# Group-norm linear attention in raw Bass: statistics products moved to the output ring's PSUM banks, with step order on PE, ACT and Pool reshuffled

A Trainium2 kernel in raw Bass, reviewed for correctness before it was run.

## The reference

~~~python
import numpy as np
import jax
import jax.numpy as jnp
def _softmax(x, axis=-1):
    return jax.nn.softmax(x, axis=axis)
def _gelu(x):
    return jax.nn.gelu(x, approximate=True)
def _silu(x):
    return jax.nn.silu(x)
def _sigmoid(x):
    return jax.nn.sigmoid(x)
def _layernorm(x, axis=-1, eps=1e-5):
    m = jnp.mean(x, axis=axis, keepdims=True)
    v = jnp.var(x, axis=axis, keepdims=True)
    return (x - m) / jnp.sqrt(v + eps)
def _scatter_add(tgt, idx, src, axis=0):
    return tgt.at[idx].add(src)
def _segment_sum(src, seg, n):
    return jax.ops.segment_sum(src, seg, n)
kernel_name = 'mk_conv_preact_d1_conv_nchw512_98533f'
def setup_inputs(seed: int = 0):
    np.random.seed(seed)
    _w = jnp.asarray
    def _rec_inputs():
        import jax
        import jax.numpy as jnp
        _gk = jax.random.key(seed)
        x = -0.000125 + 0.9999 * jax.random.normal(jax.random.fold_in(_gk, 1), (16, 512, 64, 64), jnp.float32)
        return x
    x = _rec_inputs()
    def _L0_conv_setup():
        import jax, jax.numpy as jnp
        import numpy as np
        B, C, H, W = (16, 512, 64, 64)
        D = C // 8
        key = jax.random.key(seed)
        ks = jax.random.split(key, 8)
        s = 0.02
        x = jax.random.normal(ks[0], (B, C, H, W), dtype=jnp.float32)
        Wq = jax.random.normal(ks[1], (D, C), dtype=jnp.float32) * s
        bq = jnp.zeros((D,), dtype=jnp.float32)
        Wk = jax.random.normal(ks[2], (D, C), dtype=jnp.float32) * s
        bk = jnp.zeros((D,), dtype=jnp.float32)
        Wv = jax.random.normal(ks[3], (C, C), dtype=jnp.float32) * s
        bv = jnp.zeros((C,), dtype=jnp.float32)
        gamma = jnp.full((1,), 0.5, dtype=jnp.float32)
        return {'x': x, 'Wq': Wq, 'bq': bq, 'Wk': Wk, 'bk': bk, 'Wv': Wv, 'bv': bv, 'gamma': gamma}
    _L0_conv_all = _L0_conv_setup()
    _L0_conv_in = {k: v for k, v in _L0_conv_all.items() if k in ('Wq', 'bq', 'Wk', 'bk', 'Wv', 'bv', 'gamma', )}
    del _L0_conv_all
    return {
        "x": x,
        "L0_conv_Wq": _L0_conv_in["Wq"],
        "L0_conv_bq": _L0_conv_in["bq"],
        "L0_conv_Wk": _L0_conv_in["Wk"],
        "L0_conv_bk": _L0_conv_in["bk"],
        "L0_conv_Wv": _L0_conv_in["Wv"],
        "L0_conv_bv": _L0_conv_in["bv"],
        "L0_conv_gamma": _L0_conv_in["gamma"],
    }
def reference(x, L0_conv_Wq, L0_conv_bq, L0_conv_Wk, L0_conv_bk, L0_conv_Wv, L0_conv_bv, L0_conv_gamma):
    import jax
    import jax.numpy as jnp
    def _L0_conv_ref(x, Wq, bq, Wk, bk, Wv, bv, gamma):
        import jax, jax.numpy as jnp
        import numpy as np
        B, C, H, W = (16, 512, 64, 64)
        D = C // 8
        b, c, h, w = x.shape
        n = h * w
        xf = x.reshape(b, c, n)
        q = jnp.einsum('bcn,dc->bdn', xf, Wq) + bq[None, :, None]
        k = jnp.einsum('bcn,dc->bdn', xf, Wk) + bk[None, :, None]
        v = jnp.einsum('bcn,oc->bon', xf, Wv) + bv[None, :, None]
        vk = jnp.einsum('bcn,bdn->bcd', v, k)
        out = jnp.einsum('bcd,bdn->bcn', vk, q)
        out = out.reshape(b, c, h, w)
        return gamma * out + x
    def _gn(v, G=32, eps=1e-5):
        B_, C_, H_, W_ = v.shape
        g = v.reshape(B_, G, C_ // G, H_, W_)
        m = jnp.mean(g, axis=(2, 3, 4), keepdims=True)
        s = jnp.var(g, axis=(2, 3, 4), keepdims=True)
        return ((g - m) / jnp.sqrt(s + eps)).reshape(v.shape)
    def _ln_c(v, eps=1e-6):
        m = jnp.mean(v, axis=1, keepdims=True)
        s = jnp.var(v, axis=1, keepdims=True)
        return (v - m) / jnp.sqrt(s + eps)
    def _ln_t(v, eps=1e-5):
        m = jnp.mean(v, axis=-1, keepdims=True)
        s = jnp.var(v, axis=-1, keepdims=True)
        return (v - m) / jnp.sqrt(s + eps)
    def _to_tokens(v):
        B_, C_, H_, W_ = v.shape
        return v.reshape(B_, C_, H_ * W_).transpose(0, 2, 1)
    def _from_tokens(t, like):
        B_, C_, H_, W_ = like.shape
        return t.transpose(0, 2, 1).reshape(B_, C_, H_, W_)
    x = x + _L0_conv_ref(_gn(x), L0_conv_Wq, L0_conv_bq, L0_conv_Wk, L0_conv_bk, L0_conv_Wv, L0_conv_bv, L0_conv_gamma)
    return x
_drawn_inputs = setup_inputs
def setup_inputs(seed=0):
    import zlib
    import numpy as np
    out = dict(_drawn_inputs(seed))
    spreads = {'L0_conv_bq': (0.0, 0.1), 'L0_conv_bk': (0.0, 0.1), 'L0_conv_bv': (0.0, 0.1)}
    factors = {}
    for name, (base, spread) in spreads.items():
        noise = np.random.default_rng([zlib.crc32(name.encode()), seed]).standard_normal(out[name].shape)
        drawn = base * np.exp(spread * noise) if base else spread * noise
        out[name] = jnp.asarray(drawn.astype(out[name].dtype))
    for name, factor in factors.items():
        out[name] = (out[name] * factor).astype(out[name].dtype)
    return out
~~~

## The kernel before

This version passed the check below.

~~~python
import concourse.bass as bass
from concourse import mybir
from contextlib import ExitStack
def bass_groupnorm_linear_attention(
    nc: bass.Bass,
    x: bass.AP,
    Wq: bass.AP,
    bq: bass.AP,
    Wk: bass.AP,
    bk: bass.AP,
    Wv: bass.AP,
    bv: bass.AP,
    gamma: bass.AP,
    out: bass.AP,
):
    f32, f32r = mybir.dt.float32, mybir.dt.float32r
    ALU = mybir.AluOpType
    ACT = mybir.ActivationFunctionType
    P = 128
    IMAGES, C, HEIGHT, WIDTH = x.shape
    N = HEIGHT * WIDTH
    D = Wq.shape[0]
    CC = C // P
    TN = 512
    TILES = N // TN
    CHUNKS = TN // P
    STEPS = TILES * CHUNKS
    GROUP = C // 32
    EPS = 1e-5
    Q_OWN = 4
    LAG = CHUNKS
    assert 2 * D == P and CC == CHUNKS and IMAGES % 2 == 0
    STEP_SUM = LAG // 2
    STEP_J = STEP_SUM + 1
    STEP_VK = STEP_SUM + 2
    STEP_OUT = STEP_SUM + 3
    UNITS = TILES * CC
    PART = 2
    PARTS = UNITS // PART
    LOAD_LAG = 2
    UNITS_AT = [0] * STEPS
    left = UNITS
    for s in range(STEP_OUT, STEPS):
        UNITS_AT[s] = min(2, left)
        left -= UNITS_AT[s]
    UNITS_BEFORE = [sum(UNITS_AT[:s]) for s in range(STEPS + 1)]
    PROJECT_AT = [[] for _ in range(STEPS)]
    for n in range(UNITS):
        PROJECT_AT[max(n // 2, n - 2)].append((n // CC, n % CC))
    TILE_OUT_AT = {}
    for s in range(STEPS):
        for t, c in PROJECT_AT[s]:
            if c == CC - 1:
                TILE_OUT_AT[s + 1] = t
    SUM_AT = [[2 * s - LAG, 2 * s - LAG + 1] if s < LAG // 2 else [s - LAG] if s >= LAG else []
              for s in range(STEPS)]
    STEP_STATS = STEP_OUT + 5
    STEP_SCALE = STEPS - 4
    STEP_KSUM = 2 * CHUNKS
    KSUM_TILES = sum(s <= STEP_KSUM for s in TILE_OUT_AT)
    STAT_PRODUCTS = 4
    STAT_PRODUCT_AT = {STEP_SCALE: 0, STEP_SCALE + 1: 1}
    OWN_PRODUCT_AT = {0: 2, STEP_KSUM: 3}
    STATS_AT = [[] for _ in range(STEPS)]
    for n in range(TILES * CC):
        STATS_AT[STEP_STATS + n * (STEP_SCALE - STEP_STATS) // UNITS].append((n // CC, n % CC))
    first_left = STEP_SCALE - CC
    RESIDUAL_AT = [[s - CC] if CC <= s < STEP_SCALE else [] for s in range(STEPS)]
    for n in range(first_left, UNITS):
        RESIDUAL_AT[(n - first_left) // 2].append(n - UNITS)
    BY_DVE, BY_POOL = range(2)
    LOW_BY = [BY_POOL if s % 2 else BY_DVE for s in range(STEPS)]
    RING_SMALL = 2
    RING = RING_SMALL + UNITS
    x_v = x.rearrange("b (c p) h w -> b p c (h w)", p=P)
    out_v = out.rearrange("b (c p) h w -> b p c (h w)", p=P)
    ctx = ExitStack()
    with ctx:
        def sb(name, shape, dt=f32):
            return ctx.enter_context(nc.sbuf_tensor(name, shape, dt))
        def pb(name, shape, dt=f32):
            return ctx.enter_context(nc.psum_tensor(name, shape, dt))
        def sem(name):
            return ctx.enter_context(nc.semaphore(name))
        X = [sb(f"X{i}", [P, CC, N]) for i in range(2)]
        q_own = [sb(f"q_own{i}", [P, Q_OWN, TN], f32r) for i in range(2)]
        q_shared = sb("q_shared", [P, TILES - Q_OWN, TN], f32r)
        xT_hi = sb("xT_hi", [P, CHUNKS, C], f32r)
        xT_lo = sb("xT_lo", [P, CHUNKS, C], f32r)
        xT_whole = sb("xT_whole", [P, C])
        kT_hl = [sb(f"kT_hl{i}", [P, CHUNKS, P], f32r) for i in range(2)]
        k_row = sb("k_row", [P, TN])
        k_nat = k_row[D:P, :]
        bv_row = k_row[0:1, 0:C]
        W_raw = sb("W_raw", [P, CC, P])
        W_fold = [sb(f"W_fold{i}", [P, CC, P]) for i in range(2)]
        WvT = sb("WvT", [P, CC, C])
        ST = sb("ST", [P, C])
        ksum_beta = sb("ksum_beta", [P, CC, P])
        SC = ST[:, :].rearrange("p (c j) -> p c j", j=P)
        VK_hi = sb("VK_hi", [P, C], f32r)
        VK_lo = sb("VK_lo", [P, C], f32r)
        identity = sb("identity", [P, P])
        fold_halves = sb("fold_halves", [P, P])
        group_mean = sb("group_mean", [P, P])
        all_n = sb("all_n", [P, P])
        bn = sb("bn", [P, CC, TILES, 6])
        mv = sb("mv", [P, CC, 2])
        dev = sb("dev", [P, CC])
        e2 = sb("e2", [P, CC])
        gvar = sb("gvar", [P, CC])
        dev2 = sb("dev2", [P, CC])
        minus_half = sb("minus_half", [P, CC])
        beta_mean = sb("beta_mean", [P, CC, 2])
        b_raw = sb("b_raw", [P, 1])
        gamma_col = sb("gamma_col", [P, 1])
        kmean = sb("kmean", [P, 1])
        ksum_rows = sb("ksum_rows", [P, P])
        neg_mean = [sb(f"neg_mean{i}", [P, CC]) for i in range(2)]
        scale_a = [sb(f"scale_a{i}", [P, CC]) for i in range(2)]
        scale_a1 = [sb(f"scale_a1{i}", [P, CC]) for i in range(2)]
        beta = [sb(f"beta{i}", [P, CC]) for i in range(2)]
        b_fold = [sb(f"b_fold{i}", [P, 1]) for i in range(2)]
        ksum_all = [sb(f"ksum_all{i}", [P, P]) for i in range(2)]
        Wv_nat = X[1][:, 0, 0:CC * C].rearrange("p (o c) -> p o c", c=C)
        W_nat = X[1][:, 1, 0:C]
        ps_qk = [pb(f"ps_qk{i}", [P, TN]) for i in range(2)]
        ps_xT = [pb(f"ps_xT{i}", [P, C]) for i in range(2)]
        ps_kT = pb("ps_kT", [P, TN])
        ps_S = pb("ps_S", [P, C])
        ps_ring = [pb(f"ps_ring{i}", [P, TN]) for i in range(2)]
        s_weights = sem("s_weights")
        s_x = [[sem(f"s_x{i}_{r}") for r in range(PARTS)] for i in range(2)]
        s_y = [sem(f"s_y{r}") for r in range(PARTS)]
        s_const0 = sem("s_const0")
        s_const = sem("s_const")
        s_wt = sem("s_wt")
        s_wc = sem("s_wc")
        s_bn = sem("s_bn")
        s_mean = sem("s_mean")
        s_stat = sem("s_stat")
        s_sprod = sem("s_sprod")
        s_taken = sem("s_taken")
        s_fold = sem("s_fold")
        s_proj = sem("s_proj")
        s_xT = sem("s_xT")
        s_kT = sem("s_kT")
        s_S = sem("s_S")
        s_k = sem("s_k")
        s_qhi = sem("s_qhi")
        s_qlo = sem("s_qlo")
        s_kThi = sem("s_kThi")
        s_kTlo = sem("s_kTlo")
        s_xThi = sem("s_xThi")
        s_xTwhole = sem("s_xTwhole")
        s_xTlo = [sem("s_xTlo_dve"), sem("s_xTlo_pool")]
        s_sum = sem("s_sum")
        s_ring = sem("s_ring")
        s_free = sem("s_free")
        s_res = sem("s_res")
        s_kb = sem("s_kb")
        s_passed = sem("s_passed")
        block = ctx.enter_context(nc.Block())
        def tile_no(p, t):
            return p * TILES + t
        def step_no(p, s):
            return p * STEPS + s
        def settle(eng):
            eng.sem_inc(s_passed, 1)
        def q_tile(parity, t):
            return q_own[parity][:, t, :] if t < Q_OWN else q_shared[:, t - Q_OWN, :]
        def low_no(p, s):
            return p * LOW_BY.count(LOW_BY[s]) + LOW_BY[:s].count(LOW_BY[s])
        def is_int(v):
            return isinstance(v, int)
        def ring_small(p, k):
            return (p - 1) * RING + k
        def ring_out(p, u):
            return ring_small(p, RING_SMALL + u)
        def ring_read(number):
            return number + 3
        STAT = 5
        SMALL = 2
        def periods(eng, period):
            period(0, 0)
            with eng.Fori(0, IMAGES // 2 - 1) as it:
                period(it * 2 + 1, 1)
                period(it * 2 + 2, 0)
            period(IMAGES - 1, 1)
            period(IMAGES, 0)
        def wait_count(eng, s, value):
            if not is_int(value) or value > 0:
                eng.wait_ge(s, value)
        @block.sync
        def _(sp):
            sp.dma_start(W_nat[0:D, :], Wq).then_inc(s_weights, 16)
            sp.dma_start(W_nat[D:P, :], Wk).then_inc(s_weights, 16)
            sp.dma_start(Wv_nat, Wv.rearrange("(o p) c -> p o c", p=P)).then_inc(s_weights, 16)
            with nc.allow_non_contiguous_dma(reason="one bias per partition"):
                sp.dma_start(b_raw[0:D, :], bq.rearrange("(p a) -> p a", a=1)).then_inc(s_weights, 16)
                sp.dma_start(b_raw[D:P, :], bk.rearrange("(p a) -> p a", a=1)).then_inc(s_weights, 16)
                sp.dma_start(gamma_col[:, :], gamma.rearrange("(a n) -> a n", a=1).to_broadcast([P, 1]))\
                    .then_inc(s_weights, 16)
            sp.dma_start(bv_row, bv.rearrange("(a n) -> a n", a=1)).then_inc(s_weights, 16)
            def part(array, r):
                t, c = r * PART // CC, r * PART % CC
                return array[:, c:c + PART, t * TN:(t + 1) * TN]
            def load(p, buffer, r):
                sp.dma_start(part(X[buffer], r), part(x_v[p], r)).then_inc(s_x[buffer][r], 16)
            for r in range(PARTS):
                load(0, 0, r)
            sp.wait_ge(s_wc, CC + 1)
            for r in range(PARTS):
                load(1, 1, r)
            def period(p, parity):
                if is_int(p) and p == 0:
                    return
                other = 1 - parity
                loads = not (is_int(p) and p >= IMAGES - 1)
                for r in range(PARTS + LOAD_LAG):
                    if r < PARTS:
                        sp.wait_ge(s_free, ring_read(ring_out(p, (r + 1) * PART - 1)))
                        sp.dma_start(part(out_v[p - 1], r), part(X[other], r)).then_inc(s_y[r], 16)
                    if loads and r >= LOAD_LAG:
                        sp.wait_ge(s_y[r - LOAD_LAG], p * 16)
                        load(p + 1, other, r - LOAD_LAG)
            periods(sp, period)
            for r in range(PARTS):
                sp.wait_ge(s_y[r], IMAGES * 16)
        @block.gpsimd
        def _(pool):
            nc.gpsimd.memset(identity[:, :], 0.0).then_inc(s_const0, 1)
            nc.gpsimd.memset(group_mean[:, :], 1.0 / GROUP).then_inc(s_const0, 1)
            nc.gpsimd.memset(all_n[:, :], float(N)).then_inc(s_const0, 1)
            nc.gpsimd.memset(minus_half[:, :], -0.5).then_inc(s_const0, 1)
            pool.wait_ge(s_const0, 4)
            nc.gpsimd.affine_select(out=identity[:, :], in_=identity[:, :], compare_op=ALU.not_equal, fill=1.0,
                                    base=0, pattern=[[-1, P]], channel_multiplier=1).then_inc(s_const, 1)
            gm = group_mean[:, :].rearrange("p (g c) -> p g c", c=GROUP)
            nc.gpsimd.affine_select(out=gm, in_=gm, compare_op=ALU.is_ge, fill=0.0, base=0,
                                    pattern=[[-GROUP, P // GROUP], [0, GROUP]], channel_multiplier=1)\
                .then_inc(s_const0, 1)
            pool.wait_ge(s_const0, 5)
            nc.gpsimd.affine_select(out=gm, in_=gm, compare_op=ALU.is_ge, fill=0.0, base=GROUP - 1,
                                    pattern=[[GROUP, P // GROUP], [0, GROUP]], channel_multiplier=-1)\
                .then_inc(s_const, 1)
            def chain(ins, value):
                ins.then_inc(s_stat, 1)
                pool.wait_ge(s_stat, value)
                settle(pool)
            def deviations(p, parity):
                pool.wait_ge(s_taken, p * STAT + 1)
                chain(nc.gpsimd.tensor_tensor(dev[:, :], mv[:, :, 0], neg_mean[parity][:, :], ALU.add), p * STAT + 1)
                chain(nc.gpsimd.tensor_tensor(dev2[:, :], dev[:, :], dev[:, :], ALU.mult), p * STAT + 2)
                nc.gpsimd.tensor_tensor(e2[:, :], dev2[:, :], mv[:, :, 1], ALU.add).then_inc(s_stat, 1)
            def scales(p, parity):
                a = scale_a[parity][:, :]
                pool.wait_ge(s_taken, p * STAT + 2)
                chain(nc.gpsimd.tensor_tensor(a, gvar[:, :], minus_half[:, :], ALU.pow), p * STAT + 4)
                for c in range(CC):
                    nc.gpsimd.tensor_scalar(W_fold[parity][:, c, :], W_raw[:, c, :], scale_a[parity][:, c:c + 1],
                                            1.0, ALU.mult, ALU.mult).then_inc(s_fold, 1)
                nc.gpsimd.tensor_tensor(beta[parity][:, :], a, neg_mean[parity][:, :], ALU.mult)
                nc.gpsimd.tensor_tensor(beta_mean[:, :, 0], a, neg_mean[parity][:, :], ALU.mult)
                nc.gpsimd.tensor_tensor(beta_mean[:, :, 1], a, dev[:, :], ALU.mult)
                chain(nc.gpsimd.tensor_scalar(scale_a1[parity][:, :], a, 1.0, 1.0, ALU.mult, ALU.add),
                      p * STAT + 5)
            def residual(p, parity, t, c):
                if c == 0:
                    pool.wait_ge(s_proj, tile_no(p, t) + 1)
                    pool.wait_ge(s_xT, step_no(p, (t + 1) * CHUNKS))
                    settle(pool)
                xs = X[parity][:, c, t * TN:(t + 1) * TN]
                nc.gpsimd.tensor_scalar(xs, xs, scale_a1[parity][:, c:c + 1], beta[parity][:, c:c + 1],
                                        ALU.mult, ALU.add).then_inc(s_res, 1)
            def products_ksum_beta(p, parity):
                pool.wait_ge(s_taken, p * STAT + 5)
                if not (is_int(p) and p == 0):
                    pool.wait_ge(s_free, ring_read(ring_small(p, 0)))
                settle(pool)
                for c in range(CC):
                    nc.gpsimd.tensor_scalar(ksum_beta[:, c, :], ksum_all[parity][:, :], beta[parity][:, c:c + 1],
                                            1.0, ALU.mult, ALU.mult).then_inc(s_kb, 1)
            def xT_low(p, s):
                pool.wait_ge(s_xTwhole, low_no(p, s) + 1)
                j = s % CHUNKS
                nc.gpsimd.tensor_tensor(xT_lo[:, j, :], xT_whole[:, :], xT_hi[:, j, :].bitcast(f32),
                                        ALU.subtract).then_inc(s_xTlo[BY_POOL], 1)
            def period(p, parity):
                if is_int(p) and p == IMAGES:
                    for n in [n for at in RESIDUAL_AT for n in at if n < 0]:
                        residual(p - 1, 1 - parity, TILES + n // CC, n % CC)
                    return
                for s in range(STEPS):
                    if not (is_int(p) and p == IMAGES - 1):
                        if s == STEP_SCALE:
                            deviations(p + 1, 1 - parity)
                        if s == STEP_SCALE + 1:
                            scales(p + 1, 1 - parity)
                    if s == STEP_KSUM + 4:
                        products_ksum_beta(p, parity)
                    for n in RESIDUAL_AT[s]:
                        if n >= 0:
                            residual(p, parity, n // CC, n % CC)
                        elif not (is_int(p) and p == 0):
                            residual(p - 1, 1 - parity, TILES + n // CC, n % CC)
                    if LOW_BY[s] == BY_POOL:
                        xT_low(p, s)
            pool.wait_ge(s_wc, 1)
            deviations(0, 0)
            scales(0, 0)
            periods(pool, period)
        @block.scalar
        def _(act):
            act.wait_ge(s_weights, 16 * 7)
            def tile_out(p, parity, t):
                n = tile_no(p, t)
                bank = ps_qk[t % 2]
                if t == 0:
                    act.wait_ge(s_taken, p * STAT + 3)
                act.wait_ge(s_proj, n + 1)
                wait_count(act, s_kT, n)
                nc.scalar.activation(k_nat, bank[D:P, :], ACT.Identity, bias=b_fold[parity][D:P, :]).then_inc(s_k, 1)
                if t >= Q_OWN and not (is_int(p) and p == 0):
                    act.wait_ge(s_ring, ring_out(p, (t + 1) * CC))
                nc.scalar.activation(q_tile(parity, t)[0:D, :], bank[0:D, :], ACT.Identity,
                                     bias=b_fold[parity][0:D, :]).then_inc(s_qhi, 1)
            def kT_high(p, t):
                n = tile_no(p, t)
                act.wait_ge(s_kT, n + 1)
                wait_count(act, s_S, (n - 1) * CHUNKS)
                nc.scalar.activation(kT_hl[t % 2][:, :, 0:D], ps_kT[:, 0:CHUNKS * D].rearrange("p (j d) -> p j d", d=D),
                                     ACT.Copy).then_inc(s_kThi, 1)
            def xT_high(p, s):
                g = step_no(p, s)
                act.wait_ge(s_xT, g + 1)
                wait_count(act, s_S, g - LAG + 1)
                nc.scalar.activation(xT_hi[:, s % CHUNKS, :], ps_xT[s % 2][:, :], ACT.Copy).then_inc(s_xThi, 1)
            def xT_for_pool(p, s):
                if LOW_BY[s] == BY_POOL:
                    wait_count(act, s_xTlo[BY_POOL], low_no(p, s))
                    nc.scalar.activation(xT_whole[:, :], ps_xT[s % 2][:, :], ACT.Copy).then_inc(s_xTwhole, 1)
            def statistics_taken(p, parity, k):
                act.wait_ge(s_sprod, p * STAT_PRODUCTS + k + 1)
                if k == 0:
                    nc.scalar.activation(neg_mean[parity][:, :], ps_kT[:, 0:CC], ACT.Copy, scale=-1.0)\
                        .then_inc(s_taken, 1)
                if k == 1:
                    nc.scalar.activation(gvar[:, :], ps_kT[:, 0:CC], ACT.Copy, bias=EPS).then_inc(s_taken, 1)
                if k == 2:
                    nc.scalar.activation(b_fold[parity][:, :], ps_kT[:, 0:1], ACT.Identity, bias=b_raw[:, :])
                    nc.scalar.activation(kmean[:, :], ps_kT[:, 1:2], ACT.Identity, bias=b_raw[:, :])\
                        .then_inc(s_taken, 1)
                    act.wait_ge(s_taken, p * STAT + 3)
                    nc.scalar.activation(ksum_rows[:, :], fold_halves[:, :], ACT.Copy, scale=kmean[:, :])\
                        .then_inc(s_taken, 1)
                if k == 3:
                    nc.scalar.activation(ksum_all[parity][:, :], ps_kT[:, 0:P], ACT.Copy).then_inc(s_taken, 1)
            def period(p, parity):
                tail = is_int(p) and p == IMAGES
                last = is_int(p) and p == IMAGES - 1
                for s in range(0 if tail else STEPS):
                    if s + 1 in TILE_OUT_AT:
                        tile_out(p, parity, TILE_OUT_AT[s + 1])
                    if s in TILE_OUT_AT:
                        kT_high(p, TILE_OUT_AT[s])
                    xT_high(p, s)
                    if not last and s in STAT_PRODUCT_AT:
                        statistics_taken(p + 1, 1 - parity, STAT_PRODUCT_AT[s])
                    xT_for_pool(p, s)
                    if s in OWN_PRODUCT_AT:
                        statistics_taken(p, parity, OWN_PRODUCT_AT[s])
            for k in range(2):
                statistics_taken(0, 0, k)
            periods(act, period)
        @block.tensor
        def _(pe):
            def ring(number, k, parts):
                wait_count(pe, s_free, ring_read(number - 2))
                bank = ps_ring[k % 2]
                for columns, lhsT, rhs, start, stop in parts:
                    last = nc.tensor.matmul(bank[:, columns], lhsT, rhs, start=start, stop=stop)
                last.then_inc(s_ring, 1)
            pe.wait_ge(s_const, 2)
            pe.wait_ge(s_weights, 16 * 7)
            for c in range(CC):
                last = nc.tensor.transpose(ps_xT[0][:, c * P:(c + 1) * P], W_nat[:, c * P:(c + 1) * P],
                                           identity[:, :])
            last.then_inc(s_wt, 1)
            for c in range(CC):
                wait_count(pe, s_wc, c)
                for o in range(CC):
                    last = nc.tensor.transpose(ps_xT[(c + 1) % 2][:, o * P:(o + 1) * P],
                                               Wv_nat[:, o, c * P:(c + 1) * P], identity[:, :])
                last.then_inc(s_wt, 1)
            pe.wait_ge(s_wc, CC + 1)
            def project(p, parity, t, c):
                if c == 0:
                    n = tile_no(p, t)
                    wait_count(pe, s_k, n - 1)
                    wait_count(pe, s_qlo, n - 1)
                if t == 0:
                    pe.wait_ge(s_fold, p * CC + c + 1)
                mm = nc.tensor.matmul(ps_qk[t % 2][:, :], W_fold[parity][:, c, :],
                                      X[parity][:, c, t * TN:(t + 1) * TN], start=(c == 0), stop=(c == CC - 1))
                if c == CC - 1:
                    mm.then_inc(s_proj, 1)
            def transpose_x(p, parity, s):
                if s >= 2 or not (is_int(p) and p == 0):
                    before = (p, s - 2) if s >= 2 else (p - 1, STEPS + s - 2)
                    pe.wait_ge(s_xTwhole if LOW_BY[before[1]] == BY_POOL else s_xTlo[BY_DVE], low_no(*before) + 1)
                for c in range(CC):
                    last = nc.tensor.transpose(ps_xT[s % 2][:, c * P:(c + 1) * P],
                                               X[parity][:, c, s * P:(s + 1) * P], identity[:, :])
                last.then_inc(s_xT, 1)
            def transpose_k(p, t):
                n = tile_no(p, t)
                pe.wait_ge(s_k, n + 1)
                wait_count(pe, s_kTlo, n)
                if t == 0:
                    pe.wait_ge(s_taken, p * STAT + 3)
                if t == KSUM_TILES:
                    pe.wait_ge(s_taken, p * STAT + 5)
                if t == TILES - 1 and not (is_int(p) and p == IMAGES - 1):
                    pe.wait_ge(s_taken, (p + 1) * STAT + 2)
                settle(pe)
                for j in range(CHUNKS):
                    last = nc.tensor.transpose(ps_kT[:, j * D:(j + 1) * D], k_nat[:, j * P:(j + 1) * P],
                                               identity[D:P, D:P])
                last.then_inc(s_kT, 1)
            def x_kT(p, s):
                t, j = s // CHUNKS, s % CHUNKS
                if j == 0:
                    pe.wait_ge(s_kTlo, tile_no(p, t) + 1)
                if s == 0:
                    wait_count(pe, s_sum, (p - 1) * SMALL + 1)
                pe.wait_ge(s_xTlo[LOW_BY[s]], low_no(p, s) + 1)
                nc.tensor.matmul(ps_S[:, :], kT_hl[t % 2][:, j, :], xT_hi[:, j, :], start=(s == 0), stop=False)
                nc.tensor.matmul(ps_S[:, :], kT_hl[t % 2][:, j, :], xT_lo[:, j, :], start=False,
                                 stop=(s == STEPS - 1)).then_inc(s_S, 1)
            def output_unit(p, other, u):
                t, c = u // CC, u % CC
                if u == 0:
                    pe.wait_ge(s_free, ring_read(ring_small(p, 1)))
                    pe.wait_ge(s_qlo, p * TILES)
                q = q_tile(other, t)
                everything = slice(0, TN)
                ring(ring_out(p, u), u, [(everything, VK_hi[:, c * P:(c + 1) * P], q, True, False),
                                      (everything, VK_lo[:, c * P:(c + 1) * P], q, False, True)])
            def statistics_product(p, k, tiles):
                wait_count(pe, s_kTlo, tiles)
                if k == 0:
                    pe.wait_ge(s_mean, p + 1)
                    last = nc.tensor.matmul(ps_kT[:, 0:CC], group_mean[:, :], mv[:, :, 0], start=True, stop=True)
                if k == 1:
                    pe.wait_ge(s_stat, p * STAT + 3)
                    pe.wait_ge(s_taken, p * STAT + 1)
                    last = nc.tensor.matmul(ps_kT[:, 0:CC], group_mean[:, :], e2[:, :], start=True, stop=True)
                if k == 2:
                    pe.wait_ge(s_stat, p * STAT + 5)
                    pe.wait_ge(s_taken, p * STAT + 2)
                    for c in range(CC):
                        last = nc.tensor.matmul(ps_kT[:, 0:2], W_raw[:, c, :], beta_mean[:, c, :],
                                                start=(c == 0), stop=(c == CC - 1))
                if k == 3:
                    pe.wait_ge(s_taken, p * STAT + 4)
                    last = nc.tensor.matmul(ps_kT[:, 0:P], all_n[D:P, :], ksum_rows[D:P, :], start=True, stop=True)
                last.then_inc(s_sprod, 1)
            def period(p, parity):
                tail = is_int(p) and p == IMAGES
                first = is_int(p) and p == 0
                last = is_int(p) and p == IMAGES - 1
                other = 1 - parity
                for s in range(STEPS):
                    if not tail:
                        for tile, chunk in PROJECT_AT[s]:
                            project(p, parity, tile, chunk)
                        transpose_x(p, parity, s)
                    if s == STEP_J and not first:
                        pe.wait_ge(s_sum, (p - 1) * SMALL + 1)
                        ring(ring_small(p, 0), 0, [(slice(c * P, (c + 1) * P), ST[:, c * P:(c + 1) * P],
                                                 fold_halves[:, :], True, True) for c in range(CC)])
                    if s == STEP_VK and not first:
                        pe.wait_ge(s_free, ring_read(ring_small(p, 0)))
                        ring(ring_small(p, 1), 1,
                             [(slice(0, C), SC[:, c, :], WvT[:, c, :], c == 0, False) for c in range(CC)]
                             + [(slice(0, C), ksum_all[other][0:1, :], bv_row, False, True)])
                    if not first:
                        for u in range(UNITS_BEFORE[s], UNITS_BEFORE[s + 1])[:1]:
                            output_unit(p, other, u)
                    if not tail and s in TILE_OUT_AT:
                        transpose_k(p, TILE_OUT_AT[s])
                    for step in SUM_AT[s]:
                        if step < 0 and not first:
                            x_kT(p - 1, STEPS + step)
                        if step >= 0 and not tail:
                            x_kT(p, step)
                    if not first:
                        for u in range(UNITS_BEFORE[s], UNITS_BEFORE[s + 1])[1:]:
                            output_unit(p, other, u)
                    if not tail and not last and s in STAT_PRODUCT_AT:
                        statistics_product(p + 1, STAT_PRODUCT_AT[s],
                                           tile_no(p, sum(out <= s for out in TILE_OUT_AT)))
                    if not tail and s in OWN_PRODUCT_AT:
                        statistics_product(p, OWN_PRODUCT_AT[s],
                                           tile_no(p, sum(out <= s for out in TILE_OUT_AT)))
            for k in range(2):
                statistics_product(0, k, 0)
            periods(pe, period)
        @block.vector
        def _(dve):
            dve.wait_ge(s_const, 2)
            for h in range(2):
                nc.vector.tensor_tensor(fold_halves[:, h * D:(h + 1) * D], identity[:, 0:D], identity[:, D:P],
                                        ALU.add).then_inc(s_free, 1)
            dve.wait_ge(s_wt, 1)
            nc.vector.tensor_copy(W_raw[:, :, :].rearrange("p c j -> p (c j)"), ps_xT[0][:, :]).then_inc(s_wc, 1)
            for c in range(CC):
                dve.wait_ge(s_wt, c + 2)
                nc.vector.tensor_copy(WvT[:, c, :], ps_xT[(c + 1) % 2][:, :]).then_inc(s_wc, 1)
            def tile_stats(p, buffer, t, c):
                if c % PART == 0:
                    dve.wait_ge(s_x[buffer][(t * CC + c) // PART], (p - buffer + 2) * 8)
                nc.vector.bn_stats(bn[:, c, t, :], X[buffer][:, c, t * TN:(t + 1) * TN]).then_inc(s_bn, 1)
            def taken(number, k):
                dve.wait_ge(s_ring, number + 1)
                return ps_ring[k % 2]
            def means(p):
                dve.wait_ge(s_bn, (p + 1) * TILES * CC)
                settle(dve)
                for c in range(CC):
                    last = nc.vector.bn_aggr(mv[:, c, :], bn[:, c, :, :].rearrange("p t k -> p (t k)"))
                last.then_inc(s_mean, 1)
            def q_low(p, parity, t):
                q = q_tile(parity, t)
                dve.wait_ge(s_qhi, tile_no(p, t) + 1)
                nc.vector.scalar_tensor_tensor(out=q[D:P, :], in0=ps_qk[t % 2][0:D, :],
                                               scalar=b_fold[parity][0:D, :],
                                               in1=q[0:D, :].bitcast(f32),
                                               op0=ALU.add, op1=ALU.subtract).then_inc(s_qlo, 1)
            def kT_low(p, t):
                dve.wait_ge(s_kThi, tile_no(p, t) + 1)
                nc.vector.tensor_tensor(kT_hl[t % 2][:, :, D:P],
                                        ps_kT[:, 0:CHUNKS * D].rearrange("p (j d) -> p j d", d=D),
                                        kT_hl[t % 2][:, :, 0:D].bitcast(f32), ALU.subtract).then_inc(s_kTlo, 1)
            def xT_low(p, s):
                j = s % CHUNKS
                dve.wait_ge(s_xThi, step_no(p, s) + 1)
                nc.vector.tensor_tensor(xT_lo[:, j, :], ps_xT[s % 2][:, :], xT_hi[:, j, :].bitcast(f32),
                                        ALU.subtract).then_inc(s_xTlo[BY_DVE], 1)
            def gather_sum(p):
                dve.wait_ge(s_S, p * STEPS)
                nc.vector.tensor_copy(ST[:, :], ps_S[:, :]).then_inc(s_sum, 1)
            def normalise_sum(p, other):
                bank = taken(ring_small(p, 0), 0)
                dve.wait_ge(s_kb, p * CC)
                for c in range(CC):
                    last = nc.vector.scalar_tensor_tensor(out=SC[:, c, :], in0=bank[:, c * P:(c + 1) * P],
                                                          scalar=scale_a[other][:, c:c + 1],
                                                          in1=ksum_beta[:, c, :], op0=ALU.mult, op1=ALU.add)
                last.then_inc(s_free, 1)
            def split_vk(p):
                bank = taken(ring_small(p, 1), 1)
                nc.vector.tensor_scalar(VK_hi[:, :], bank[:, :], gamma_col[:, :], None, ALU.mult)\
                    .then_inc(s_sum, 1)
                dve.wait_ge(s_sum, p * SMALL)
                nc.vector.scalar_tensor_tensor(out=VK_lo[:, :], in0=bank[:, :], scalar=gamma_col[:, :],
                                               in1=VK_hi[:, :].bitcast(f32), op0=ALU.mult, op1=ALU.subtract)\
                    .then_inc(s_free, 1)
            def result(p, other, u):
                t, c = u // CC, u % CC
                bank = taken(ring_out(p, u), u)
                dve.wait_ge(s_res, ((p - 1) * TILES + t) * CC + c + 1)
                y = X[other][:, c, t * TN:(t + 1) * TN]
                nc.vector.tensor_tensor(y, bank[:, :], y, ALU.add).then_inc(s_free, 1)
            def period(p, parity):
                tail = is_int(p) and p == IMAGES
                first = is_int(p) and p == 0
                last = is_int(p) and p == IMAGES - 1
                other = 1 - parity
                for s in range(STEPS):
                    if s == STEP_SUM and not first:
                        gather_sum(p)
                    if s in TILE_OUT_AT and not tail:
                        q_low(p, parity, TILE_OUT_AT[s])
                        kT_low(p, TILE_OUT_AT[s])
                    if not first:
                        if s == STEP_J:
                            normalise_sum(p, other)
                        if s == STEP_VK:
                            split_vk(p)
                        for u in range(UNITS_BEFORE[s], UNITS_BEFORE[s + 1]):
                            result(p, other, u)
                    if not tail:
                        if LOW_BY[s] == BY_DVE:
                            xT_low(p, s)
                        if not last:
                            for tile, chunk in STATS_AT[s]:
                                tile_stats(p + 1, other, tile, chunk)
                            if s == STEP_SCALE - 1:
                                means(p + 1)
            dve.wait_ge(s_weights, 16 * 7)
            for t in range(TILES):
                for c in range(CC):
                    tile_stats(0, 0, t, c)
            means(0)
            periods(dve, period)
_INS = ['x', 'L0_conv_Wq', 'L0_conv_bq', 'L0_conv_Wk', 'L0_conv_bk', 'L0_conv_Wv', 'L0_conv_bv', 'L0_conv_gamma']
def kernel(**inputs):
    import numpy as _np
    import concourse.bacc as _bacc
    from concourse import mybir as _mybir
    from concourse.bass_utils import run_bass_kernel_spmd as _run
    nc = _bacc.Bacc("TRN2", target_bir_lowering=False, num_devices=1)
    arrays, args = {}, []
    for name in _INS:
        a = _np.ascontiguousarray(inputs[name])
        arrays[f"in_{name}_dram"] = a
        args.append(nc.dram_tensor(f"in_{name}_dram", a.shape, _mybir.dt.from_np(a.dtype), kind="ExternalInput").ap())
    shape, dtype = inputs['x'].shape, _mybir.dt.from_np(_np.dtype('float32'))
    args.append(nc.dram_tensor("out_0_dram", shape, dtype, kind="ExternalOutput").ap())
    bass_groupnorm_linear_attention(nc, *args)
    r = _run(nc, [arrays], core_ids=[0])
    return r.results[0]["out_0_dram"]
~~~

## The change

The per-image statistics products (mean, variance, folded bias) leave `ps_kT` and use the two `ps_ring` banks, which stand idle between the last output unit of one image and the first small product of the next. The transposes of k then no longer wait on the statistics. At the period boundary the left-over x·kᵀ sums and the first x transpose now run before the projection that needs the folded weights, and the high half of q is split off after the x copy. The VK and first output products start on the operand that is ready first, and two more low-part subtractions per image go from the Vector engine to Pool.

~~~diff
--- before.py
+++ after.py
@@ -58,19 +58,18 @@
     STEP_SCALE = STEPS - 4
     STEP_KSUM = 2 * CHUNKS
     KSUM_TILES = sum(s <= STEP_KSUM for s in TILE_OUT_AT)
     STAT_PRODUCTS = 4
-    STAT_PRODUCT_AT = {STEP_SCALE: 0, STEP_SCALE + 1: 1}
-    OWN_PRODUCT_AT = {0: 2, STEP_KSUM: 3}
     STATS_AT = [[] for _ in range(STEPS)]
     for n in range(TILES * CC):
         STATS_AT[STEP_STATS + n * (STEP_SCALE - STEP_STATS) // UNITS].append((n // CC, n % CC))
     first_left = STEP_SCALE - CC
     RESIDUAL_AT = [[s - CC] if CC <= s < STEP_SCALE else [] for s in range(STEPS)]
     for n in range(first_left, UNITS):
         RESIDUAL_AT[(n - first_left) // 2].append(n - UNITS)
     BY_DVE, BY_POOL = range(2)
-    LOW_BY = [BY_POOL if s % 2 else BY_DVE for s in range(STEPS)]
+    POOL_TOO = [3 * CHUNKS, 4 * CHUNKS]
+    LOW_BY = [BY_POOL if s % 2 or s in POOL_TOO else BY_DVE for s in range(STEPS)]
     RING_SMALL = 2
     RING = RING_SMALL + UNITS
     x_v = x.rearrange("b (c p) h w -> b p c (h w)", p=P)
     out_v = out.rearrange("b (c p) h w -> b p c (h w)", p=P)
@@ -292,11 +291,11 @@
                         residual(p - 1, 1 - parity, TILES + n // CC, n % CC)
                     return
                 for s in range(STEPS):
                     if not (is_int(p) and p == IMAGES - 1):
-                        if s == STEP_SCALE:
+                        if s == STEP_SCALE + 1:
                             deviations(p + 1, 1 - parity)
-                        if s == STEP_SCALE + 1:
+                        if s == STEP_SCALE + 2:
                             scales(p + 1, 1 - parity)
                     if s == STEP_KSUM + 4:
                         products_ksum_beta(p, parity)
                     for n in RESIDUAL_AT[s]:
@@ -312,19 +311,19 @@
             periods(pool, period)
         @block.scalar
         def _(act):
             act.wait_ge(s_weights, 16 * 7)
-            def tile_out(p, parity, t):
+            def k_out(p, parity, t):
                 n = tile_no(p, t)
-                bank = ps_qk[t % 2]
                 if t == 0:
                     act.wait_ge(s_taken, p * STAT + 3)
                 act.wait_ge(s_proj, n + 1)
                 wait_count(act, s_kT, n)
-                nc.scalar.activation(k_nat, bank[D:P, :], ACT.Identity, bias=b_fold[parity][D:P, :]).then_inc(s_k, 1)
+                nc.scalar.activation(k_nat, ps_qk[t % 2][D:P, :], ACT.Identity, bias=b_fold[parity][D:P, :]).then_inc(s_k, 1)
+            def q_high(p, parity, t):
                 if t >= Q_OWN and not (is_int(p) and p == 0):
                     act.wait_ge(s_ring, ring_out(p, (t + 1) * CC))
-                nc.scalar.activation(q_tile(parity, t)[0:D, :], bank[0:D, :], ACT.Identity,
+                nc.scalar.activation(q_tile(parity, t)[0:D, :], ps_qk[t % 2][0:D, :], ACT.Identity,
                                      bias=b_fold[parity][0:D, :]).then_inc(s_qhi, 1)
             def kT_high(p, t):
                 n = tile_no(p, t)
                 act.wait_ge(s_kT, n + 1)
@@ -342,15 +341,15 @@
                     nc.scalar.activation(xT_whole[:, :], ps_xT[s % 2][:, :], ACT.Copy).then_inc(s_xTwhole, 1)
             def statistics_taken(p, parity, k):
                 act.wait_ge(s_sprod, p * STAT_PRODUCTS + k + 1)
                 if k == 0:
-                    nc.scalar.activation(neg_mean[parity][:, :], ps_kT[:, 0:CC], ACT.Copy, scale=-1.0)\
+                    nc.scalar.activation(neg_mean[parity][:, :], ps_ring[0][:, 0:CC], ACT.Copy, scale=-1.0)\
                         .then_inc(s_taken, 1)
                 if k == 1:
-                    nc.scalar.activation(gvar[:, :], ps_kT[:, 0:CC], ACT.Copy, bias=EPS).then_inc(s_taken, 1)
+                    nc.scalar.activation(gvar[:, :], ps_ring[1][:, 0:CC], ACT.Copy, bias=EPS).then_inc(s_taken, 1)
                 if k == 2:
-                    nc.scalar.activation(b_fold[parity][:, :], ps_kT[:, 0:1], ACT.Identity, bias=b_raw[:, :])
-                    nc.scalar.activation(kmean[:, :], ps_kT[:, 1:2], ACT.Identity, bias=b_raw[:, :])\
+                    nc.scalar.activation(b_fold[parity][:, :], ps_ring[0][:, 0:1], ACT.Identity, bias=b_raw[:, :])
+                    nc.scalar.activation(kmean[:, :], ps_ring[0][:, 1:2], ACT.Identity, bias=b_raw[:, :])\
                         .then_inc(s_taken, 1)
                     act.wait_ge(s_taken, p * STAT + 3)
                     nc.scalar.activation(ksum_rows[:, :], fold_halves[:, :], ACT.Copy, scale=kmean[:, :])\
                         .then_inc(s_taken, 1)
@@ -360,28 +359,28 @@
                 tail = is_int(p) and p == IMAGES
                 last = is_int(p) and p == IMAGES - 1
                 for s in range(0 if tail else STEPS):
                     if s + 1 in TILE_OUT_AT:
-                        tile_out(p, parity, TILE_OUT_AT[s + 1])
+                        k_out(p, parity, TILE_OUT_AT[s + 1])
+                    if s == STEP_SCALE + 1 and not last:
+                        statistics_taken(p + 1, 1 - parity, 0)
                     if s in TILE_OUT_AT:
                         kT_high(p, TILE_OUT_AT[s])
                     xT_high(p, s)
-                    if not last and s in STAT_PRODUCT_AT:
-                        statistics_taken(p + 1, 1 - parity, STAT_PRODUCT_AT[s])
+                    if s + 1 in TILE_OUT_AT:
+                        q_high(p, parity, TILE_OUT_AT[s + 1])
+                    if s == STEP_SCALE + 2 and not last:
+                        statistics_taken(p + 1, 1 - parity, 1)
                     xT_for_pool(p, s)
-                    if s in OWN_PRODUCT_AT:
-                        statistics_taken(p, parity, OWN_PRODUCT_AT[s])
+                    if s == 0:
+                        statistics_taken(p, parity, 2)
+                    if s == STEP_KSUM:
+                        statistics_taken(p, parity, 3)
             for k in range(2):
                 statistics_taken(0, 0, k)
             periods(act, period)
         @block.tensor
         def _(pe):
-            def ring(number, k, parts):
-                wait_count(pe, s_free, ring_read(number - 2))
-                bank = ps_ring[k % 2]
-                for columns, lhsT, rhs, start, stop in parts:
-                    last = nc.tensor.matmul(bank[:, columns], lhsT, rhs, start=start, stop=stop)
-                last.then_inc(s_ring, 1)
             pe.wait_ge(s_const, 2)
             pe.wait_ge(s_weights, 16 * 7)
             for c in range(CC):
                 last = nc.tensor.transpose(ps_xT[0][:, c * P:(c + 1) * P], W_nat[:, c * P:(c + 1) * P],
@@ -416,14 +415,10 @@
             def transpose_k(p, t):
                 n = tile_no(p, t)
                 pe.wait_ge(s_k, n + 1)
                 wait_count(pe, s_kTlo, n)
-                if t == 0:
-                    pe.wait_ge(s_taken, p * STAT + 3)
                 if t == KSUM_TILES:
                     pe.wait_ge(s_taken, p * STAT + 5)
-                if t == TILES - 1 and not (is_int(p) and p == IMAGES - 1):
-                    pe.wait_ge(s_taken, (p + 1) * STAT + 2)
                 settle(pe)
                 for j in range(CHUNKS):
                     last = nc.tensor.transpose(ps_kT[:, j * D:(j + 1) * D], k_nat[:, j * P:(j + 1) * P],
                                                identity[D:P, D:P])
@@ -437,76 +432,107 @@
                 pe.wait_ge(s_xTlo[LOW_BY[s]], low_no(p, s) + 1)
                 nc.tensor.matmul(ps_S[:, :], kT_hl[t % 2][:, j, :], xT_hi[:, j, :], start=(s == 0), stop=False)
                 nc.tensor.matmul(ps_S[:, :], kT_hl[t % 2][:, j, :], xT_lo[:, j, :], start=False,
                                  stop=(s == STEPS - 1)).then_inc(s_S, 1)
+            def product_j(p):
+                number = ring_small(p, 0)
+                pe.wait_ge(s_free, ring_read(number - 2))
+                pe.wait_ge(s_sum, (p - 1) * SMALL + 1)
+                for c in range(CC):
+                    last = nc.tensor.matmul(ps_ring[0][:, c * P:(c + 1) * P], ST[:, c * P:(c + 1) * P],
+                                            fold_halves[:, :], start=True, stop=True)
+                last.then_inc(s_ring, 1)
+            def product_vk(p, other):
+                number = ring_small(p, 1)
+                pe.wait_ge(s_free, ring_read(number - 2))
+                nc.tensor.matmul(ps_ring[1][:, :], ksum_all[other][0:1, :], bv_row, start=True, stop=False)
+                pe.wait_ge(s_free, ring_read(ring_small(p, 0)))
+                for c in range(CC):
+                    last = nc.tensor.matmul(ps_ring[1][:, :], SC[:, c, :], WvT[:, c, :], start=False,
+                                            stop=(c == CC - 1))
+                last.then_inc(s_ring, 1)
+            def sums(p, s, first, tail):
+                for step in SUM_AT[s]:
+                    if step < 0 and not first:
+                        x_kT(p - 1, STEPS + step)
+                    if step >= 0 and not tail:
+                        x_kT(p, step)
             def output_unit(p, other, u):
                 t, c = u // CC, u % CC
+                number = ring_out(p, u)
+                if u == 0:
+                    pe.wait_ge(s_qlo, p * TILES)
+                    pe.wait_ge(s_sum, p * SMALL)
+                pe.wait_ge(s_free, ring_read(number - 2))
+                q = q_tile(other, t)
+                bank = ps_ring[u % 2]
+                nc.tensor.matmul(bank[:, :], VK_hi[:, c * P:(c + 1) * P], q, start=True, stop=False)
                 if u == 0:
                     pe.wait_ge(s_free, ring_read(ring_small(p, 1)))
-                    pe.wait_ge(s_qlo, p * TILES)
-                q = q_tile(other, t)
-                everything = slice(0, TN)
-                ring(ring_out(p, u), u, [(everything, VK_hi[:, c * P:(c + 1) * P], q, True, False),
-                                      (everything, VK_lo[:, c * P:(c + 1) * P], q, False, True)])
-            def statistics_product(p, k, tiles):
-                wait_count(pe, s_kTlo, tiles)
+                nc.tensor.matmul(bank[:, :], VK_lo[:, c * P:(c + 1) * P], q, start=False, stop=True)\
+                    .then_inc(s_ring, 1)
+            def statistics_product(p, k):
+                bank = ps_ring[k % 2] if k < 3 else ps_kT
                 if k == 0:
+                    if not (is_int(p) and p <= 1):
+                        pe.wait_ge(s_free, ring_read(ring_small(p, 0) - 1))
                     pe.wait_ge(s_mean, p + 1)
-                    last = nc.tensor.matmul(ps_kT[:, 0:CC], group_mean[:, :], mv[:, :, 0], start=True, stop=True)
+                    last = nc.tensor.matmul(bank[:, 0:CC], group_mean[:, :], mv[:, :, 0], start=True, stop=True)
                 if k == 1:
                     pe.wait_ge(s_stat, p * STAT + 3)
-                    pe.wait_ge(s_taken, p * STAT + 1)
-                    last = nc.tensor.matmul(ps_kT[:, 0:CC], group_mean[:, :], e2[:, :], start=True, stop=True)
+                    last = nc.tensor.matmul(bank[:, 0:CC], group_mean[:, :], e2[:, :], start=True, stop=True)
                 if k == 2:
                     pe.wait_ge(s_stat, p * STAT + 5)
-                    pe.wait_ge(s_taken, p * STAT + 2)
                     for c in range(CC):
-                        last = nc.tensor.matmul(ps_kT[:, 0:2], W_raw[:, c, :], beta_mean[:, c, :],
+                        last = nc.tensor.matmul(bank[:, 0:2], W_raw[:, c, :], beta_mean[:, c, :],
                                                 start=(c == 0), stop=(c == CC - 1))
                 if k == 3:
+                    wait_count(pe, s_kTlo, tile_no(p, KSUM_TILES))
                     pe.wait_ge(s_taken, p * STAT + 4)
-                    last = nc.tensor.matmul(ps_kT[:, 0:P], all_n[D:P, :], ksum_rows[D:P, :], start=True, stop=True)
+                    last = nc.tensor.matmul(bank[:, 0:P], all_n[D:P, :], ksum_rows[D:P, :], start=True, stop=True)
                 last.then_inc(s_sprod, 1)
             def period(p, parity):
                 tail = is_int(p) and p == IMAGES
                 first = is_int(p) and p == 0
                 last = is_int(p) and p == IMAGES - 1
                 other = 1 - parity
                 for s in range(STEPS):
+                    if s == 0:
+                        sums(p, s, first, tail)
+                        if not tail:
+                            transpose_x(p, parity, s)
                     if not tail:
                         for tile, chunk in PROJECT_AT[s]:
                             project(p, parity, tile, chunk)
-                        transpose_x(p, parity, s)
+                        if s == STEP_SCALE + 1 and not last:
+                            statistics_product(p + 1, 0)
+                        if s > 0:
+                            transpose_x(p, parity, s)
+                        if s == STEP_SCALE + 2 and not last:
+                            statistics_product(p + 1, 1)
                     if s == STEP_J and not first:
-                        pe.wait_ge(s_sum, (p - 1) * SMALL + 1)
-                        ring(ring_small(p, 0), 0, [(slice(c * P, (c + 1) * P), ST[:, c * P:(c + 1) * P],
-                                                 fold_halves[:, :], True, True) for c in range(CC)])
+                        if not tail:
+                            pe.wait_ge(s_taken, p * STAT + 3)
+                            settle(pe)
+                        product_j(p)
                     if s == STEP_VK and not first:
-                        pe.wait_ge(s_free, ring_read(ring_small(p, 0)))
-                        ring(ring_small(p, 1), 1,
-                             [(slice(0, C), SC[:, c, :], WvT[:, c, :], c == 0, False) for c in range(CC)]
-                             + [(slice(0, C), ksum_all[other][0:1, :], bv_row, False, True)])
+                        product_vk(p, other)
                     if not first:
                         for u in range(UNITS_BEFORE[s], UNITS_BEFORE[s + 1])[:1]:
                             output_unit(p, other, u)
                     if not tail and s in TILE_OUT_AT:
                         transpose_k(p, TILE_OUT_AT[s])
-                    for step in SUM_AT[s]:
-                        if step < 0 and not first:
-                            x_kT(p - 1, STEPS + step)
-                        if step >= 0 and not tail:
-                            x_kT(p, step)
+                    if s > 0:
+                        sums(p, s, first, tail)
                     if not first:
                         for u in range(UNITS_BEFORE[s], UNITS_BEFORE[s + 1])[1:]:
                             output_unit(p, other, u)
-                    if not tail and not last and s in STAT_PRODUCT_AT:
-                        statistics_product(p + 1, STAT_PRODUCT_AT[s],
-                                           tile_no(p, sum(out <= s for out in TILE_OUT_AT)))
-                    if not tail and s in OWN_PRODUCT_AT:
-                        statistics_product(p, OWN_PRODUCT_AT[s],
-                                           tile_no(p, sum(out <= s for out in TILE_OUT_AT)))
+                    if not tail and s == 0:
+                        statistics_product(p, 2)
+                    if not tail and s == STEP_KSUM:
+                        statistics_product(p, 3)
             for k in range(2):
-                statistics_product(0, k, 0)
+                statistics_product(0, k)
             periods(pe, period)
         @block.vector
         def _(dve):
             dve.wait_ge(s_const, 2)
~~~

## The check

The check is the build for the chip, then a run in the instruction-level simulator with its race detector on. The run must end, and the outputs must be finite and agree with the reference within bounds. The ways it can end:

A. it passes
B. a data race: two accesses to the same memory (SBUF, PSUM or DRAM) that nothing orders, a PSUM bank conflict among them
C. a semaphore race: a wait that different increments can meet, or an increment or clear that is not ordered with a wait and can change what the wait sees
D. deadlock or hang: instructions wait on each other for ever, whether the build finds the cycle, the simulator stops, or the run times out
E. NaN or inf turns up in an output or on the way
F. wrong values: finite, but they differ from the reference by more than the check allows
G. a read of memory that was never written or still holds another tile's data, or an access out of bounds
H. the build refuses the kernel: no space, an operand or instruction that the hardware rules do not allow, or a check of the builder such as low-precision accumulation
I. the chip stops the program with an error

## The review, before the run

Constants: STEPS=32, TILES=8, RING=34, STEP_J=3, STEP_VK=4, STEP_OUT=5, STEP_SCALE=28, STEP_KSUM=8, KSUM_TILES=2. Output units run in steps 5 to 20. `TILE_OUT_AT` keys are 2, 6, …, 30.

**Least trusted: `ps_ring` shared by statistics and ring.**
- k=0 (PE step 29) waits `ring_read(ring_small(p, 0) - 1)`. With two initial `s_free` increments this is exactly unit 31 of the current period. It is skipped only for p≤1, when no ring product has run. `s_mean` (DVE step 27, after the results) also implies it.
- k=1 writes `ps_ring[1]` after `s_stat` p·5+3, which follows k=0.
- k=2 overwrites bank 0 after `s_stat` p·5+5. Pool reaches that only after `s_taken` p·5+2, so ACT has read both earlier products.
- `product_j` waits `s_taken` p·5+3, which follows both k=2 reads. `product_vk` follows it on PE, so the `gvar` read of bank 1 is covered.
- In period 0, with no `product_j`, `transpose_k` at t=2 waits `s_taken` 5 before k=0 for image 1.
- The tail has no statistics, so skipping the wait there is right.
- ACT reads banks 0, 1, 0 and `ps_kT`, matching `ps_ring[k % 2] if k < 3 else ps_kT`.

**`ps_kT`.** Only `transpose_k` and k=3 remain. k=3 waits `s_kTlo` for tiles 0 and 1. `transpose_k(2)` waits `s_taken` p·5+5. The two dropped waits guarded products that have left this bank.

**Transpose before projection at step 0.** `transpose_x(p, parity, 0)` now precedes the `s_fold` wait that used to show x was loaded. PE has already waited `s_mean` ≥ p+1 in `statistics_product(p, 0)`, and DVE signals that after every `s_x` wait. `ps_xT[0]` is guarded by the step-30 low part.

**Ring counts.** There are still 34 `s_ring` increments per period. `product_vk` starts with the bias row and `start=True`, then waits for `normalise_sum` before reading `SC`. Output unit 0 waits `s_sum` ≥ 2p (`VK_hi` written), then `s_free` for bank 0, then `s_free` for `VK_lo`. Unit 1's own wait also covers `VK_lo`. For p=1 the `product_j` threshold is 1, met by `fold_halves`.

**`LOW_BY` with steps 12 and 16 on Pool.** Pool takes 18 steps and DVE 14; `low_no` counts both from the list. Steps 11, 12, 13 and 15, 16, 17 now run back to back through the single `xT_whole`. ACT waits `s_xTlo[BY_POOL]` ≥ `low_no(p, s)` before each overwrite. `xT_lo[:, 0, :]` changes writer between DVE and Pool; `xT_high` waits `s_S` for step s−4, whose matmul waited for the earlier writer. `transpose_x(14)` and `(18)` select `s_xTwhole`.

**Split of `tile_out`.** `q_low` still waits `s_qhi`, and `project` of tile t+2 waits `s_k` and `s_qlo`, so `ps_qk` is safe. The `q_shared` reuse wait is kept.

**Deadlock.**
- Step 29: PE finishes tile 7 and k=0; ACT takes `k_out` and then k=0; Pool runs `deviations`.
- Step 30: PE's k=1 needs only that Pool work. ACT's `kT_high(7)` follows PE's `transpose_k(7)`, then ACT takes k=1 and Pool runs `scales`.
- Next step 0: the sums need Pool's low part 29 and DVE's `kT_low(7)`. Both precede any wait on the new period.
- - `xT_high(s)` needs `x_kT(s-4)`, issued by PE step s without needing ACT's step s.
- Product order on PE and take order on ACT agree: 2, 3, next 0, next 1.

**Other.** SBUF tensors, PSUM banks and semaphores are unchanged. No removed name is still referenced. Every accumulation group opens with `start=True`. Numerics change only in the addition order of VK.

Chances: A 88%, B 4%, C 1%, D 3%, E 0.5%, F 1.5%, G 0.5%, H 1%, I 0.5%.

Forecast: A

## The result

The version passed the check.

## Why

No earlier try and no run with a part left out is shown. The account below rests on the code and on the pass; every slip named here is not run.

**Statistics in `ps_ring`.** Three products of an image share two banks with 34 ring products per period.
- Entering: for image p, k=0 waits `ring_read(ring_small(p, 0) - 1)`. That equals 34·(p−1)+2: the two initial `s_free` increments plus every ring read through period p−1. For image 2 it is 36, the count after output unit 31 of period 1. A threshold one lower would name unit 30, so that line alone would no longer state that all reads were over. `s_mean` follows those reads in Vector program order too, so whether that slip would show is not settled.
- Between products: k=2 reuses bank 0 once `s_stat` reaches p·5+5. Pool counts that far only after `s_taken` p·5+2, when ACT has read both earlier products.
- Leaving: `pe.wait_ge(s_taken, p * STAT + 3)` stands before `product_j(p)`, behind both ACT reads of k=2. `product_vk` follows on PE, which also covers the `gvar` read in bank 1. The line repeats an order that already holds: `transpose_k` of tile 0 in step 2 waits for `s_k`, and ACT raises that count in `k_out` only after its own wait for `s_taken` p·5+3.
- Period 0 has no `product_j`. There `transpose_k` for tile 2 waits `s_taken` 5 before image 1's k=0 in step 29.

**`ps_kT`.** The dropped waits guarded products that no longer live there. Product k=3 stays, and both its guards stay: `wait_count(pe, s_kTlo, tile_no(p, KSUM_TILES))` before it, and the `t == KSUM_TILES` wait after it.

**VK and output unit 0.** The bias row opens the VK group with `start=True`; it reads only `ksum_all[other]` and `bv_row`, both long written, and waits for bank 1 to be free. `SC` is read after `ring_read(ring_small(p, 0))`. Had `start` stayed on `c == 0`, that matmul would have overwritten the bias row. Output unit 0 waits `s_sum` ≥ 2p for `VK_hi`, then `s_free` 34·(p−1)+3 for bank 0, then 34·(p−1)+4 for `VK_lo`. Its first matmul may write bank 0 while `split_vk` still reads bank 1.

**Step 0.** `transpose_x` now runs ahead of the `s_fold` wait. The loads are still ordered: PE passed `pe.wait_ge(s_mean, p + 1)` in k=0, and the Vector engine signals that after its `s_x` waits.

**Steps 12 and 16 on Pool.** `low_no` and every selector of `s_xTlo` or `s_xTwhole` read the same `LOW_BY` list, so all counts move together to 18 and 14. A selector left on `s % 2` would have waited on the wrong engine's count. The single `xT_whole` is held by `wait_count(act, s_xTlo[BY_POOL], low_no(p, s))`.

**No cycle at the period's end.** Pool's `deviations` moved to step 29 and `scales` to step 30, beside the products and takes they depend on. In step 30 PE issues k=1 before `transpose_k` of tile 7, while ACT has `kT_high` before its k=1 take. That is harmless: PE's k=1 waits for Pool's `deviations` in step 29, which waits for ACT's k=0 take in step 29, which waits for PE's k=0 in step 29; none of these waits for `kT_high` of tile 7.

What the evidence does not settle: which of the overlapping guards is strictly needed, and whether the new order is faster.

## On a chip

The pass says nothing of speed, and a chip run is not shown. The Trainium skill's PSUM page says two engines on one bank and quadrant at once raise an error and spoil data; the code's semaphores order the shared `ps_ring` accesses traced here whatever the timing. How close float32r products on silicon come to the simulator's numbers rests on nothing shown.

## The review in hindsight

The forecast was right. The deciding step was treating `ps_ring` as a bank pair with two kinds of tenant and checking each handover with numbers: ring to k=0, k=0 and k=1 to k=2, k=2 to `product_j`. It also looked at the periods where a guard is absent: p ≤ 1, period 0 without `product_j`, and the tail.

Closing the step 0 reordering through `s_mean` was the other necessary step, since the `s_fold` wait no longer comes first there.

Small gaps remain. The review's line on output unit 0 leaves out the `s_qlo` wait that covers q, though the code keeps it. It also did not say that the early `VK_hi` matmul and the running `split_vk` use different banks, which is what keeps that overlap free of a bank conflict. Neither affects the verdict.

## What to carry to other kernels

When a product moves into a PSUM bank that another stream owns, check both handovers: the last read of the old tenant before the first write, and the last read of the newcomer before the old tenant returns. Do it again for the first and last periods, where a guard may be skipped.
When an instruction is moved ahead of a wait, find which earlier wait on the same engine still shows its inputs are ready.
When work moves between engines, check that every count and every semaphore choice comes from the same list.
